# A change to a kernel

A Trainium2 kernel in Tile for eight cores. Each change is traced through the code before it is run; then its result is given, and at the end why.

## The inputs

From the reference program:

~~~python
kernel_name = 'mk_seq_postln_d1_jaxref_r4_bf6818'
~~~

The reference program's inputs, by name, type and shape, before any split over the cores:

~~~text
L0_attn_x: bfloat16 [4, 2048, 256]
L0_attn_Wqkv: bfloat16 [768, 256]
L0_attn_bqkv: bfloat16 [768]
L0_attn_Wpre: bfloat16 [16, 16]
L0_attn_Wpost: bfloat16 [16, 16]
L0_attn_Wout: bfloat16 [256, 256]
L0_attn_bout: bfloat16 [256]
L0_ffn_ln_gamma: bfloat16 [256]
L0_ffn_ln_beta: bfloat16 [256]
L0_ffn_mu: bfloat16 [256, 16, 16]
L0_ffn_scale: bfloat16 [1]
L0_ffn_w1: bfloat16 [16, 256, 64]
L0_ffn_b1: bfloat16 [16, 64]
L0_ffn_w2: bfloat16 [16, 64, 256]
L0_ffn_b2: bfloat16 [16, 256]
~~~

## The kernel

This version passes the check below.

~~~python
import contextlib
import ml_dtypes
import numpy as np
import concourse.bass as bass
from concourse import mybir
from concourse.kernels.custom_comms.operand import get_peer_info
from concourse.libnrt import ArmIdentity
BF = mybir.dt.bfloat16
F32 = mybir.dt.float32
ACT = mybir.ActivationFunctionType
ALU = mybir.AluOpType
AX = mybir.AxisListType.X
ENG = mybir.EngineType
POOL = mybir.EngineType.Pool
N = 2048
C = 256
OWN = 1024
NBLK = 8
NHB = 16
NSTEP = 128
LAG = 2
Z_LO, Z_HI, S_MAX2 = 1e-25, 1e30, 900.0
QK_SCALE = 0.25
LN_EPS = 1e-5
BATCH = ("core_a", "core_b")
def input_shard_spec():
    return {"L0_attn_x": (BATCH, None, None)}
def _peer(arm, rank):
    me = arm.logical
    to = next(
        k for k in (ArmIdentity(i, n=128) for i in range(128)) if k.logical == me - me % 8 + rank
    )
    return get_peer_info(arm.pa, to.pa)
def kernel(tc, ins, outs):
    nc = tc.nc
    nc_allow = nc.allow_low_precision(reason="bf16 operands")
    with nc_allow, nc.allow_non_contiguous_dma(reason="small weight layouts"):
        _body(tc, ins, outs)
def _body(tc, ins, outs):
    nc = tc.nc
    V, S, G, T = nc.vector, nc.scalar, nc.gpsimd, nc.tensor
    x = ins["L0_attn_x"]
    out = outs[0]
    pid = nc.partition_id()
    half = pid % 2
    bf = ml_dtypes.bfloat16
    inv = 1.0 / 10000.0 ** (np.arange(0, 16, 2, dtype=np.float32) / 16)
    fr = np.arange(N, dtype=np.float32)[None, :] * inv[:, None]
    cos_d = nc.inline_tensor(np.tile(np.cos(fr), (16, 1)).astype(bf), name="cos_t")
    sin_d = nc.inline_tensor(np.tile(np.sin(fr), (16, 1)).astype(bf), name="sin_t")
    p = np.arange(128)
    cst = np.zeros((128, 394), np.float32)
    cst[:, 392] = (p // 16) % 2 == 0
    cst[:, 393] = (p // 16) % 2 == 1
    cst[:, :128] = np.eye(128)
    cst[:, 128:136] = (p[:, None] % 8) == np.arange(8)[None, :]
    cst[:16, 136:264] = (p[None, :] // 8) == np.arange(16)[:, None]
    cst[:8, 264:392] = (p[None, :] // 16) == np.arange(8)[:, None]
    cst_d = nc.inline_tensor(cst.astype(bf), name="cst_t")
    st = contextlib.ExitStack()
    with st:
        cp = st.enter_context(tc.sbuf_pool(name="const", bufs=1))
        keep = st.enter_context(tc.sbuf_pool(name="keep", bufs=1))
        xs = keep.tile([128, 16, C], BF, name="xs")
        xv = x[0, :, :]
        cs = cp.tile([128, 394], BF, name="cs")
        wq = cp.tile([128, 6, C], BF, name="wq")
        brow = cp.tile([1, 512], BF, name="brow")
        bz = cp.tile([128, C], BF, name="bz")
        bv_b = cp.tile([128, C], BF, name="bv_b")
        onesb = cp.tile([128, 128], BF, name="onesb")
        V.memset(bz[:], 0.0)
        V.memset(onesb[:], 1.0)
        wpp = cp.tile([16, 32], BF, name="wpp")
        cos_s = keep.tile([128, N], BF, name="cos_s")
        sin_s = keep.tile([128, N], BF, name="sin_s")
        own, oth = half * OWN, OWN - half * OWN
        nc.sync.dma_start(out=cs[:], in_=cst_d[:, :])
        nc.scalar.dma_start(out=wq[:], in_=ins["L0_attn_Wqkv"][:, :].rearrange("(t p) c -> p t c", p=128))
        for k, (base, o) in enumerate(((own, 0), (own, 512), (oth, 0), (oth, 512))):
            eng = nc.sync if k % 2 == 0 else nc.scalar
            eng.dma_start(
                out=xs[:, k * 4 : (k + 1) * 4, :],
                in_=xv[bass.ds(base + o, 512), :].rearrange("(t p) c -> p t c", p=128),
            )
            if k == 0:
                nc.sync.dma_start(out=cos_s[:, 0:OWN], in_=cos_d[:, bass.ds(own, OWN)])
                nc.scalar.dma_start(out=sin_s[:, 0:OWN], in_=sin_d[:, bass.ds(own, OWN)])
        nc.sync.dma_start(out=cos_s[:, OWN:N], in_=cos_d[:, bass.ds(oth, OWN)])
        nc.scalar.dma_start(out=sin_s[:, OWN:N], in_=sin_d[:, bass.ds(oth, OWN)])
        G.dma_start(out=brow[:], in_=ins["L0_attn_bqkv"][0:512].unsqueeze(0))
        G.dma_start(out=wpp[:, 0:16], in_=ins["L0_attn_Wpre"][:, :].rearrange("g h -> h g"))
        G.dma_start(out=wpp[:, 16:32], in_=ins["L0_attn_Wpost"][:, :].rearrange("g h -> h g"))
        scl = cp.tile([128, 1], BF, name="scl")
        G.dma_start(out=scl[:], in_=ins["L0_ffn_scale"][:].partition_broadcast(128))
        G.dma_start(out=bv_b[:], in_=ins["L0_attn_bqkv"][512:768].partition_broadcast(128))
        G.dma_start(out=bz[0:1, :], in_=ins["L0_attn_bout"][:].unsqueeze(0))
        ident = cs[:, 0:128]
        mask8 = cs[:, 128:136]
        e16 = cs[0:16, 136:264]
        e8 = cs[0:8, 264:392]
        wo = cp.tile([128, 2, C], BF, name="wo")
        nc.sync.dma_start(out=wo[:], in_=ins["L0_attn_Wout"][:, :].rearrange("(t p) c -> p t c", p=128))
        vecs = cp.tile([128, 2, C], BF, name="vecs")
        for i, nm in enumerate(["L0_ffn_ln_gamma", "L0_ffn_ln_beta"]):
            G.dma_start(out=vecs[:, i, :], in_=ins[nm][:].partition_broadcast(128))
        gam_b, bet_b = (vecs[:, i, :] for i in range(2))
        mu = cp.tile([128, 2, C], BF, name="mu")
        G.dma_start(out=mu[:], in_=ins["L0_ffn_mu"][:, :, :].rearrange("(c p) e s -> p c (e s)", p=128))
        w1 = cp.tile([128, 2, 16, 64], BF, name="w1")
        for c in range(2):
            G.dma_start(
                out=w1[:, c], in_=ins["L0_ffn_w1"][:, c * 128 : (c + 1) * 128, :].rearrange("e p h -> p e h")
            )
        w2 = cp.tile([128, 8, C], BF, name="w2")
        G.dma_start(
            out=w2[:], in_=ins["L0_ffn_w2"][:, :, :].rearrange("e h d -> (e h) d").rearrange("(k p) d -> p k d", p=128)
        )
        b1r = cp.tile([8, 128], BF, name="b1r")
        G.dma_start(out=b1r[:], in_=ins["L0_ffn_b1"][:, :].rearrange("(k e) h -> k (e h)", e=2))
        b2r = cp.tile([8, 2, C], BF, name="b2r")
        G.dma_start(out=b2r[:], in_=ins["L0_ffn_b2"][:, :].rearrange("(c e) d -> e c d", c=2))
        kT = keep.tile([128, 2, N], BF, name="kT")
        qT = keep.tile([128, 2, OWN], BF, name="qT")
        vv = keep.tile([128, 16, C], BF, name="vv")
        xT = keep.tile([128, 2, N], BF, name="xT")
        x1a = xT[:].rearrange("p c n -> p (c n)").bitcast(F32).rearrange("p (b c) -> p b c", c=C)
        xn1 = keep.tile([128, NBLK, C + 1], BF, name="xn1")
        dsp = cos_s[:].rearrange("p (b c) -> p b c", c=C)
        cmb = sin_s[:].rearrange("p (b e n) -> p b e n", e=2, n=128)
        zc = keep.tile([128, NBLK], F32, name="zc")
        wT = cp.tile([128, 2, 2, 2, 16, 8], BF, name="wT")
        wvT = cp.tile([128, 2, C], BF, name="wvT")
        wpb = cp.tile([128, 32], BF, name="wpb")
        bqk = cp.tile([128, 4], F32, name="bqk")
        brp = cp.tile([1, 2, 2, 16, 8], BF, name="brp")
        wblk = cp.tile([128, 16, 8], BF, name="wblk")
        muu = cp.tile([128, 2, C], BF, name="muu")
        woT = cp.tile([128, 2, C], BF, name="woT")
        b1T = cp.tile([128, 8], F32, name="b1T")
        gamf = cp.tile([128, C], F32, name="gamf")
        mhalf = cp.tile([128, 2], F32, name="mhalf")
        epsc = cp.tile([128, 1], F32, name="epsc")
        onesf = cp.tile([128, 1], F32, name="onesf")
        part = keep.tile([128, 2, C + 2], F32, name="part")
        hbd = keep.tile([128, 8, 32], BF, name="hbd")
        zall = keep.tile([128, NSTEP], F32, name="zall")
        fl = keep.tile([128, NSTEP + 4], F32, name="fl")
        V.memset(mhalf[:], -0.5)
        V.memset(epsc[:], LN_EPS)
        hmask = cp.tile([128, 2], F32, name="hmask")
        cgam = cp.tile([128, 1], F32, name="cgam")
        V.memset(cgam[:], (1.0 + LN_EPS) ** -0.5)
        V.memset(onesf[:], 1.0)
        G.memset(xn1[:, :, C : C + 1], 1.0)
        G.memset(part[:, :, C + 1 : C + 2], 0.0)
        G.memset(hbd[:], 0.0)
        qp = st.enter_context(tc.sbuf_pool(name="qp", bufs=2))
        pp = st.enter_context(tc.sbuf_pool(name="pp", bufs=4))
        ap_ = st.enter_context(tc.sbuf_pool(name="ap", bufs=2))
        ep = st.enter_context(tc.sbuf_pool(name="ep", bufs=2))
        psL = st.enter_context(tc.psum_pool(name="psL", bufs=2))
        wu0 = ep.tile([128, 2, 512], BF, name="ta", bufs=2)
        V.memset(wu0[:], 0.0)
        psA = st.enter_context(tc.psum_pool(name="psA", bufs=2))
        psO = st.enter_context(tc.psum_pool(name="psO", bufs=1))
        psM = st.enter_context(tc.psum_pool(name="psM", bufs=1))
        def w_tr(t):
            pool, nm = (psM, "pm") if t % 2 else (psO, "oacc")
            ps = pool.tile([128, 2, 128], BF, name=nm)
            for c in range(2):
                T.transpose(ps[:, c, :], wq[:, t, c * 128 : (c + 1) * 128], ident)
            if t < 4:
                s_, hh = t // 2, (t % 2) * 8
                for c in range(2):
                    (V.tensor_copy if c == 0 else S.copy)(
                        wT[:, c, s_, :, hh : hh + 8, :],
                        ps[:, c, :].rearrange("p (h t d) -> p t h d", h=8, t=2),
                    )
            else:
                return lambda: S.copy(wvT[:, :, (t - 4) * 128 : (t - 3) * 128], ps[:])
        def x_tr(tg):
            ps = psL.tile([128, 2, 2, 128], BF, name="lg")
            for c in range(2):
                for t in range(2):
                    T.transpose(ps[:, c, t, :], xs[:, tg * 2 + t, c * 128 : (c + 1) * 128], ident)
            (V.tensor_copy if tg % 2 == 0 else S.copy)(
                xT[:, :, tg * 256 : (tg + 1) * 256], ps[:].rearrange("p c t n -> p c (t n)")
            )
        def proj_mm(s_, ch):
            rk = ep.tile([128, 2, 512], BF, name="rk", bufs=4)
            for t in range(2):
                ps = psA.tile([128, 512], F32, name="pa")
                for c in range(2):
                    T.matmul(
                        ps[:],
                        lhsT=wT[:, c, s_, t].rearrange("p h d -> p (h d)"),
                        rhs=xT[:, c, ch * 512 : (ch + 1) * 512],
                        start=c == 0,
                        stop=c == 1,
                    )
                S.activation(rk[:, t, :], ps[:], ACT.Identity, bias=bqk[:, s_ * 2 + t : s_ * 2 + t + 1])
            return rk
        def rope(rk, ch, dst, E, lo=0, hi=512):
            n = hi - lo
            sl = slice(ch * 512 + lo, ch * 512 + hi)
            ta = ep.tile([128, 2, 512], BF, name="ta", bufs=2)
            tb = ep.tile([128, 2, 512], BF, name="tb", bufs=2)
            V.tensor_tensor(
                out=ta[:, :, 0:n],
                in0=rk[:, :, lo:hi],
                in1=cos_s[:, sl].unsqueeze(1).to_broadcast([128, 2, n]),
                op=ALU.mult,
            )
            for t in range(2):
                E.tensor_tensor(out=tb[:, t, 0:n], in0=rk[:, 1 - t, lo:hi], in1=sin_s[:, sl], op=ALU.mult)
            V.tensor_tensor(out=dst[:, 0, sl], in0=ta[:, 0, 0:n], in1=tb[:, 0, 0:n], op=ALU.subtract)
            V.tensor_tensor(out=dst[:, 1, sl], in0=ta[:, 1, 0:n], in1=tb[:, 1, 0:n], op=ALU.add)
        qm, Pt, Wz, at, oacc, osb = {}, {}, {}, {}, {}, {}
        def qmix(qt, qsl, E, s0=0, s1=16):
            for c in range(2):
                E.tensor_tensor(
                    out=qt[:, c, s0:s1],
                    in0=qsl[:, c, s0 * 8 : s1 * 8]
                    .rearrange("p (s i) -> p s i", i=8)
                    .unsqueeze(2)
                    .to_broadcast([128, s1 - s0, 16, 8]),
                    in1=wpb[:, 0:16].unsqueeze(1).unsqueeze(3).to_broadcast([128, s1 - s0, 16, 8]),
                    op=ALU.mult,
                )
        def make_qmix(blk):
            qm[blk] = qp.tile([128, 2, 16, 16, 8], BF, name="qmix")
            qmix(qm[blk], qT[:, :, blk * 128 : (blk + 1) * 128], G)
        man = tc.manual_schedule(engines={ENG.PE, ENG.Activation, ENG.DVE, POOL})
        man.__enter__()
        wu = psL.tile([128, 512], F32, name="lg")
        for _ in range(9):
            T.matmul(wu[:], lhsT=wu0[:, 0, 0:128], rhs=wu0[:, 1], start=True, stop=True)
        for t in (0, 1):
            w_tr(t)
        x_tr(0)
        x_tr(1)
        for s_ in range(2):
            V.tensor_copy(
                brp[:, s_], brow[:, s_ * 256 : (s_ + 1) * 256].rearrange("o (h t d) -> o t h d", h=16, t=2)
            )
        ps = psM.tile([128, 512], F32, name="pm")
        for s_ in range(2):
            for t in range(2):
                k = 32 + s_ * 2 + t
                T.matmul(
                    ps[:, k : k + 1],
                    lhsT=brp[:, s_, t].rearrange("o h d -> o (h d)"),
                    rhs=onesb[0:1, 0:1],
                    start=True,
                    stop=True,
                )
        T.matmul(ps[:, 0:32], lhsT=e16, rhs=wpp[:], start=True, stop=True)
        V.tensor_copy(bqk[:], ps[:, 32:36])
        V.tensor_copy(hmask[:], cs[:, 392:394])
        V.tensor_copy(wpb[:], ps[:, 0:32])
        rk0 = proj_mm(0, 0)
        for t in (2, 3):
            w_tr(t)
        x_tr(2)
        x_tr(3)
        rk1 = proj_mm(1, 0)
        rope(rk0, 0, qT, V, 0, 128)
        qm[0] = qp.tile([128, 2, 16, 16, 8], BF, name="qmix")
        qmix(qm[0], qT[:, :, 0:128], V, 0, 2)
        x_tr(4)
        x_tr(5)
        rk2 = proj_mm(1, 1)
        rope(rk1, 0, kT, V)
        x_tr(6)
        x_tr(7)
        rk3 = proj_mm(1, 2)
        rope(rk2, 1, kT, G)
        wv_cp = [w_tr(4), w_tr(5)]
        rk4 = proj_mm(1, 3)
        for f in wv_cp:
            f()
        rope(rk3, 2, kT, V)
        rope(rk4, 3, kT, G)
        qmix(qm[0], qT[:, :, 0:128], G, 2, 4)
        for s0 in (4, 8, 12):
            qmix(qm[0], qT[:, :, 0:128], G, s0, s0 + 4)
        V.tensor_tensor(
            out=wblk[:],
            in0=wpb[:, 16:32].unsqueeze(2).to_broadcast([128, 16, 8]),
            in1=mask8.unsqueeze(1).to_broadcast([128, 16, 8]),
            op=ALU.mult,
        )
        def v_proj(j2, pool=psM, nm="pm"):
            ps = pool.tile([128, 2, C], F32, name=nm)
            for j in range(2):
                jc = j2 * 2 + j
                for c in range(2):
                    T.matmul(
                        ps[:, j],
                        lhsT=xT[:, c, jc * 128 : (jc + 1) * 128],
                        rhs=wvT[:, c, :],
                        start=c == 0,
                        stop=c == 1,
                    )
            V.tensor_tensor(
                out=vv[:, j2 * 2 : j2 * 2 + 2, :],
                in0=ps[:],
                in1=bv_b[:].unsqueeze(1).to_broadcast([128, 2, C]),
                op=ALU.add,
            )
        def prep_wout(os_):
            for o in os_:
                ps = psM.tile([128, 2, 128], BF, name="pm")
                for c in range(2):
                    T.transpose(ps[:, c, :], wo[:, o, c * 128 : (c + 1) * 128], ident)
                V.tensor_copy(woT[:, :, o * 128 : (o + 1) * 128], ps[:])
        mun = {}
        def prep_mu():
            ps = psM.tile([128, 2, 2, 128], BF, name="pm")
            for e in range(2):
                for c in range(2):
                    T.transpose(ps[:, e, c, :], mu[:, c, e * 128 : (e + 1) * 128], ident)
            muT = ep.tile([128, 2, C], F32, name="ta", bufs=2)
            V.tensor_copy(muT[:], ps[:].rearrange("p e c d -> p e (c d)"))
            nr = ep.tile([128, 4], F32, name="nr", bufs=1)
            sq = ep.tile([128, C], F32, name="jk", bufs=1)
            for e in range(2):
                S.activation(sq[:], muT[:, e], ACT.Square, accum_out=nr[:, e : e + 1])
            V.tensor_scalar(out=nr[:, 0:2], in0=nr[:, 0:2], scalar1=1e-24, scalar2=None, op0=ALU.max)
            G.tensor_tensor(out=nr[:, 0:2], in0=nr[:, 0:2], in1=mhalf[:], op=ALU.pow)
            G.tensor_tensor(out=nr[:, 2:4], in0=nr[:, 0:2], in1=scl[:].to_broadcast([128, 2]), op=ALU.mult)
            G.tensor_tensor(out=gamf[:], in0=gam_b, in1=cgam[:].to_broadcast([128, C]), op=ALU.mult)
            mun[0] = (muT, nr)
        def prep_mu2():
            muT, nr = mun[0]
            mub = ep.tile([128, 2, C], BF, name="mub", bufs=1)
            for e in range(2):
                V.tensor_scalar(
                    out=mub[:, e], in0=muT[:, e], scalar1=nr[:, 2 + e : 3 + e], scalar2=None, op0=ALU.mult
                )
            mun[1] = mub
        def prep_mu3():
            mub = mun[1]
            ps = psM.tile([128, 2, 2, 128], BF, name="pm")
            for c in range(2):
                for e in range(2):
                    T.transpose(ps[:, c, e, :], mub[:, e, c * 128 : (c + 1) * 128], ident)
            V.tensor_copy(muu[:], ps[:].rearrange("p c e n -> p c (e n)"))
        def prep_ffn2():
            ps = psM.tile([128, 128], BF, name="pm")
            T.transpose(ps[:, 0:8], b1r[:], ident[0:8, 0:8])
            V.tensor_copy(b1T[:], ps[:, 0:8])
        lt = {}
        def z_to_w(z):
            rz = pp.tile([128, 1], F32, name="rz")
            V.reciprocal(rz[:], z)
            wz = pp.tile([128, 128], BF, name="wz")
            V.tensor_scalar(
                out=wz[:], in0=wblk[:].rearrange("p g i -> p (g i)"), scalar1=rz[:], scalar2=None, op0=ALU.mult
            )
            return wz
        def qk_mm(dst, qt, s, q, cs_=(0, 1)):
            for c in cs_:
                T.matmul(
                    dst,
                    lhsT=qt[:, c, s].rearrange("p g i -> p (g i)"),
                    rhs=kT[:, c, q * 512 : (q + 1) * 512],
                    start=c == 0,
                    stop=c == 1,
                )
        def qk(n, q, c):
            blk, s = n // 16, n % 16
            if c == 0:
                if q == 0:
                    Pt[n] = pp.tile([128, N], BF, name="P")
                    Wz[n] = pp.tile([128, 2], F32, name="zz")
                if q % 2 == 0:
                    lt[0] = psL.tile([128, 1024], F32, name="lg")
            o = (q % 2) * 512
            qk_mm(lt[0][:, o : o + 512], qm[blk], s, q, (c,))
            if c == 0:
                return
            if q % 2 == 1:
                h = q // 2
                S.activation(
                    Pt[n][:, h * 1024 : (h + 1) * 1024],
                    lt[0][:],
                    ACT.Exp,
                    scale=QK_SCALE,
                    accum_out=Wz[n][:, h : h + 1],
                )
        def z_step(n):
            zz = Wz[n]
            V.tensor_tensor(out=zall[:, n : n + 1], in0=zz[:, 0:1], in1=zz[:, 1:2], op=ALU.add)
            Wz[n] = z_to_w(zall[:, n : n + 1])
        def post_mm(P, wz, a, s, jq, jls=(0, 1, 2, 3), act=False, pa=None):
            for jl in jls:
                if jl == 0:
                    lt[1] = psA.tile([128, 512], F32, name="pa") if pa is None else pa
                pa = lt[1]
                jc = jq * 4 + jl
                T.matmul(
                    pa[:, jl * 128 : (jl + 1) * 128],
                    lhsT=P[:, jc * 128 : (jc + 1) * 128],
                    rhs=wz[:],
                    start=True,
                    stop=True,
                )
                if jl == 3:
                    (S.copy if act else V.tensor_copy)(
                        a[:, jq * 4 : (jq + 1) * 4, :, s * 8 : (s + 1) * 8],
                        pa[:].rearrange("p (j g i) -> p j g i", j=4, g=16),
                    )
        def post(m, jq, jl):
            hb, s = m // 8, m % 8
            if s == 0 and jq == 0 and jl == 0:
                at[hb] = ap_.tile([128, 16, 16, 64], BF, name="at")
            k = (m - (NSTEP - 4)) * 4 + jq
            act = k in (0, 2, 6, 8) or (jq % 2 == 0 and (10 <= m < 15 or m >= 16 and m % 16 in (5, 6)))
            post_mm(Pt[m], Wz[m], at[hb], s, jq, (jl,), act)
        def av_mm(oa, a, jcs, lo=0, hi=64, off=0):
            for jc in jcs:
                for hp in range(8):
                    t, g = hp % 4, hp // 4
                    T.matmul(
                        oa[t * 32 : (t + 1) * 32, g, :, lo - off : hi - off],
                        lhsT=vv[:, jc, hp * 32 : (hp + 1) * 32],
                        rhs=a[:, jc, 2 * hp : 2 * hp + 2, lo:hi],
                        start=jc == 0 and g == 0,
                        stop=jc == 15 and g == 1,
                        tile_position=(0, t * 32),
                    )
        def av_out(oa, oT, o, n=64):
            tmp = ep.tile([128, 2, 64], F32, name="avt", bufs=1)
            V.tensor_scalar(out=tmp[:, :, 0:n], in0=oa[:, :, 0, :], scalar1=hmask[:, 0:1], scalar2=None, op0=ALU.mult)
            V.scalar_tensor_tensor(
                out=oT[:, :, o : o + n],
                in0=oa[:, :, 1, :],
                scalar=hmask[:, 1:2],
                in1=tmp[:, :, 0:n],
                op0=ALU.mult,
                op1=ALU.add,
            )
        def av_tile(hb):
            oacc[hb] = psO.tile([128, 2, 2, 64], F32, name="oacc")
            return oacc[hb]
        def av_end(hb):
            blk, b2 = hb // 2, hb % 2
            if b2 == 0:
                osb[blk] = ep.tile([128, 2, 128], BF, name="oT")
            av_out(oacc[hb], osb[blk], b2 * 64)
        def av(hb):
            av_mm(av_tile(hb), at[hb], range(0, 16))
            av_end(hb)
        def epilogue(oT, bsl, fb=None, tail=False):
            def at_blk(t):
                return t[:, bsl, :].rearrange("p o c -> p (o c)")
            py = psM.tile([128, C], F32, name="pm")
            T.matmul(py[:], lhsT=onesb[:], rhs=bz[:], start=True, stop=False)
            for c in range(2):
                T.matmul(py[:], lhsT=oT[:, c, :], rhs=woT[:, c, :], start=False, stop=c == 1)
            r = ep.tile([128, C], F32, name="r")
            V.tensor_tensor(out=r[:], in0=py[:], in1=at_blk(xs), op=ALU.add)
            mv = ep.tile([128, 16], F32, name="mv")
            V.bn_stats(mv[:, 0:6], r[:])
            V.bn_aggr(mv[:, 6:8], mv[:, 0:6])
            mean, var = mv[:, 6:7], mv[:, 7:8]
            for k, e in ((10, LN_EPS * LN_EPS / (1.0 + LN_EPS)), (11, LN_EPS)):
                V.tensor_scalar(out=mv[:, k : k + 1], in0=var, scalar1=e, scalar2=None, op0=ALU.add)
                G.tensor_tensor(out=mv[:, k : k + 1], in0=mv[:, k : k + 1], in1=mhalf[:, 0:1], op=ALU.pow)
            def x1_out():
                V.tensor_scalar(
                    out=at_blk(x1a), in0=r[:], scalar1=mean, scalar2=mv[:, 11:12], op0=ALU.subtract, op1=ALU.mult
                )
            t = ep.tile([128, C], F32, name="t")
            V.scalar_tensor_tensor(out=t[:], in0=r[:], scalar=mean, in1=gamf[:], op0=ALU.subtract, op1=ALU.mult)
            xn = xn1[:, bsl, 0:C].rearrange("p o c -> p (o c)")
            V.scalar_tensor_tensor(out=xn, in0=t[:], scalar=mv[:, 10:11], in1=bet_b, op0=ALU.mult, op1=ALU.add)
            yield
            yield
            pu = psM.tile([128, 2, 128], BF, name="pm")
            for c in range(2):
                T.transpose(pu[:, c, :], xn[:, c * 128 : (c + 1) * 128], ident)
            xuT = ep.tile([128, 2, 128], BF, name="xuT")
            V.tensor_copy(xuT[:], pu[:])
            jk = ep.tile([128, C], F32, name="jk", bufs=1)
            S.activation(jk[:], xn, ACT.Square, accum_out=mv[:, 12:13])
            V.tensor_scalar(out=mv[:, 13:14], in0=mv[:, 12:13], scalar1=1e-24, scalar2=None, op0=ALU.max)
            G.tensor_tensor(out=mv[:, 15:16], in0=mv[:, 13:14], in1=mhalf[:, 0:1], op=ALU.pow)
            if tail:
                x1_out()
            yield
            pl = psM.tile([128, C], F32, name="pm")
            for c in range(2):
                T.matmul(pl[:], lhsT=xuT[:, c, :], rhs=muu[:, c, :], start=c == 0, stop=c == 1)
            zcb = zc[:, bsl]
            if fb is None:
                ex = at_blk(dsp)
                S.activation(ex, pl[:], ACT.Exp, scale=mv[:, 15:16], accum_out=zcb)
            else:
                identf, lgT, nsl = fb
                lgn = ep.tile([128, C], F32, name="t")
                V.tensor_scalar(out=lgn[:], in0=pl[:], scalar1=mv[:, 15:16], scalar2=None, op0=ALU.mult)
                mx = ep.tile([128, 2], F32, name="mx")
                V.tensor_reduce(out=mx[:, 0:1], in_=lgn[:], axis=AX, op=ALU.max)
                V.tensor_scalar(out=mx[:, 1:2], in0=mx[:, 0:1], scalar1=-1.0, scalar2=None, op0=ALU.mult)
                exf = ep.tile([128, C], BF, name="exf")
                S.activation(exf[:], lgn[:], ACT.Exp, bias=mx[:, 1:2], accum_out=zcb)
                ex = exf[:]
                pt = psM.tile([128, 2, 128], F32, name="pm")
                for e in range(2):
                    T.transpose(pt[:, e, :], lgn[:, e * 128 : (e + 1) * 128], identf)
                V.tensor_copy(lgT[:, :, nsl], pt[:])
            yield
            pc = psM.tile([128, 2, 128], BF, name="pm")
            for e in range(2):
                T.transpose(pc[:, e, :], ex[:, e * 128 : (e + 1) * 128], ident)
            V.tensor_copy(cmb[:, bsl].rearrange("p o e n -> p (o e) n"), pc[:])
            yield
            if not tail:
                x1_out()
        epi = {}
        POSTS = {
            NSTEP - 2: ((0,), (1,), (2, 3), (4, 5)),
            NSTEP - 1: ((6,), (7,), (8, 9), (10, 11)),
        }
        def posts(n, q):
            if n in POSTS:
                return [(NSTEP - 4 + k // 4, k % 4) for k in POSTS[n][q]]
            return [(n - LAG, q)] if n >= LAG else []
        for n in range(NSTEP):
            if n % 16 == 4 and n // 16 + 1 < NBLK:
                make_qmix(n // 16 + 1)
            m = n - LAG
            for q in range(4):
                for k in range(2):
                    qk(n, q, k)
                for pm_, pq in posts(n, q):
                    for jl in range(4):
                        post(pm_, pq, jl)
                if n == 0 and q == 1:
                    v_proj(0)
                    v_proj(1, psO, "oacc")
                if n == 0 and q == 2:
                    v_proj(2, psA, "pa")
                    v_proj(3, psA, "pa")
                if q == 0 and 0 < n < NSTEP:
                    z_step(n - 1)
            if m >= 8 and m % 8 == 1:
                av(m // 8 - 1)
            if n == 1:
                rope(rk0, 0, qT, V, 128, 512)
                V.tensor_tensor(out=fl[:, NSTEP + 2 : NSTEP + 3], in0=scl[:], in1=scl[:], op=ALU.mult)
                V.tensor_scalar(
                    out=fl[:, NSTEP : NSTEP + 1],
                    in0=fl[:, NSTEP + 2 : NSTEP + 3],
                    scalar1=S_MAX2,
                    scalar2=None,
                    op0=ALU.is_le,
                )
            if 1 <= n < 5:
                v_proj(n + 3)
            if n == 8:
                man.__exit__(None, None, None)
                man = tc.manual_schedule(engines={ENG.PE})
                man.__enter__()
            if n == 10:
                prep_wout((0,))
            if n == 12:
                prep_wout((1,))
            if n == 13:
                prep_mu()
            if n == 15:
                prep_mu2()
            if n == 17:
                prep_mu3()
            if n == 34:
                prep_ffn2()
            if n == 11:
                rope(proj_mm(0, 1), 1, qT, V)
            if m >= 16 and m % 16 == 5:
                epi[0] = epilogue(osb[m // 16 - 1], bass.ds(m // 16 - 1, 1))
            if m >= 16 and 5 <= m % 16 < 11:
                next(epi[0], None)
        man.__exit__(None, None, None)
        man = tc.manual_schedule(engines={ENG.PE, ENG.DVE, ENG.Activation})
        man.__enter__()
        z_step(NSTEP - 1)
        V.tensor_scalar(out=fl[:, 0:NSTEP], in0=zall[:], scalar1=Z_LO, scalar2=None, op0=ALU.is_ge)
        V.scalar_tensor_tensor(
            out=fl[:, 0:NSTEP], in0=zall[:], scalar=Z_HI, in1=fl[:, 0:NSTEP], op0=ALU.is_le, op1=ALU.mult
        )
        V.tensor_reduce(out=fl[:, NSTEP + 1 : NSTEP + 2], in_=fl[:, 0 : NSTEP + 1], axis=AX, op=ALU.add)
        av_mm(av_tile(NHB - 1), at[NHB - 1], range(0, 10), 0, 56)
        lw = [psL.tile([128, 1024], F32, name="lg") for _ in range(2)]
        for jq in range(4):
            post_mm(
                Pt[NSTEP - 1],
                Wz[NSTEP - 1],
                at[NHB - 1],
                7,
                jq,
                act=jq % 2 == 0,
                pa=lw[jq - 2][:, 0:512] if jq >= 2 else None,
            )
        av_mm(oacc[NHB - 1], at[NHB - 1], range(10, 16), 0, 56)
        pf = psM.tile([128, 512], F32, name="pm")
        T.matmul(pf[0:1, 0:1], lhsT=fl[:, NSTEP + 1 : NSTEP + 2], rhs=onesf[:], start=True, stop=True)
        flag = ep.tile([1, 1], mybir.dt.int32, name="flag", bufs=1)
        av_out(oacc[NHB - 1][:, :, :, 0:56], osb[NBLK - 1], 64, 56)
        V.tensor_scalar(
            out=flag[:], in0=pf[0:1, 0:1], scalar1=128.0 * (NSTEP + 1) - 0.5, scalar2=None, op0=ALU.is_lt
        )
        ob8 = psA.tile([128, 512], F32, name="pa")
        ob8 = ob8[:, 0:32].rearrange("p (g a i) -> p g a i", g=2, a=2)
        av_mm(ob8, at[NHB - 1], range(0, 16), 56, 64, 56)
        av_out(ob8, osb[NBLK - 1], 120, 8)
        man.__exit__(None, None, None)
        def slot_mm(ps, e, bs):
            for b in bs:
                T.matmul(
                    ps[:, 0 : C + 1],
                    lhsT=dsp[:, b, e * 128 : (e + 1) * 128],
                    rhs=xn1[:, b, :],
                    start=b == 0,
                    stop=b == NBLK - 1,
                )
        def slot_out(ps, e):
            (V.tensor_copy if e == 0 else S.copy)(part[:, e, 0 : C + 1], ps[:, 0 : C + 1])
        man = tc.manual_schedule(engines={ENG.PE, ENG.DVE, ENG.Activation})
        man.__enter__()
        last = epilogue(osb[NBLK - 1], bass.ds(NBLK - 1, 1), tail=True)
        next(last)
        sl = [psL.tile([128, 1024], F32, name="lg") for _ in range(2)]
        for e in range(2):
            slot_mm(sl[e], e, range(NBLK - 1))
        next(last)
        next(last)
        fv = nc.values_load(flag[0:1, 0:1], min_val=0, max_val=1)
        next(last)
        next(last)
        for e in range(2):
            slot_mm(sl[e], e, (NBLK - 1,))
            slot_out(sl[e], e)
        for _ in last:
            pass
        man.__exit__(None, None, None)
        def fallback():
            identf = ep.tile([128, 128], F32, name="identf", bufs=1)
            V.tensor_copy(identf[:], ident)
            lgT = qp.tile([128, 2, OWN], F32, name="qmix")
            qt = qp.tile([128, 2, 16, 16, 8], BF, name="qmix")
            a = ap_.tile([128, 16, 16, 64], BF, name="at")
            with tc.For_i(0, NBLK, 1) as blk:
                qmix(qt, qT[:, :, bass.ds(blk * 128, 128)], G)
                ob = ep.tile([128, 2, 128], BF, name="oT")
                for s in range(16):
                    lgs = [psL.tile([128, 1024], F32, name="lg") for _ in range(2)]
                    mz = pp.tile([128, 8], F32, name="mz")
                    for h in range(2):
                        for q in range(2):
                            qk_mm(lgs[h][:, q * 512 : (q + 1) * 512], qt, s, h * 2 + q)
                        V.tensor_reduce(out=mz[:, h : h + 1], in_=lgs[h][:], axis=AX, op=ALU.max)
                    V.tensor_tensor(out=mz[:, 2:3], in0=mz[:, 0:1], in1=mz[:, 1:2], op=ALU.max)
                    V.tensor_scalar(out=mz[:, 3:4], in0=mz[:, 2:3], scalar1=-QK_SCALE, scalar2=None, op0=ALU.mult)
                    P = pp.tile([128, N], BF, name="P")
                    for h in range(2):
                        S.activation(
                            P[:, h * 1024 : (h + 1) * 1024],
                            lgs[h][:],
                            ACT.Exp,
                            scale=QK_SCALE,
                            bias=mz[:, 3:4],
                            accum_out=mz[:, 4 + h : 5 + h],
                        )
                    V.tensor_tensor(out=mz[:, 6:7], in0=mz[:, 4:5], in1=mz[:, 5:6], op=ALU.add)
                    wz = z_to_w(mz[:, 6:7])
                    for jq in range(4):
                        post_mm(P, wz, a, s % 8, jq)
                    if s % 8 == 7:
                        oa = psO.tile([128, 2, 2, 64], F32, name="oacc")
                        av_mm(oa, a, range(16))
                        av_out(oa, ob, s // 8 * 64)
                for _ in epilogue(ob, bass.ds(blk, 1), fb=(identf[:], lgT, bass.ds(blk * 128, 128))):
                    pass
            mcol = ep.tile([128, 2], F32, name="mx")
            V.tensor_reduce(out=part[:, :, C + 1], in_=lgT[:], axis=AX, op=ALU.max)
            V.tensor_scalar(out=mcol[:], in0=part[:, :, C + 1], scalar1=-1.0, scalar2=None, op0=ALU.mult)
            et = pp.tile([128, 2, OWN], BF, name="P")
            for e in range(2):
                S.activation(et[:, e], lgT[:, e], ACT.Exp, bias=mcol[:, e : e + 1])
            for b in range(NBLK):
                pt = psM.tile([128, 2, 128], BF, name="pm")
                for e in range(2):
                    T.transpose(pt[:, e, :], et[:, e, b * 128 : (b + 1) * 128], ident)
                V.tensor_copy(dsp[:, b, :], pt[:].rearrange("p e n -> p (e n)"))
            for e in range(2):
                ps = psL.tile([128, 1024], F32, name="lg")
                slot_mm(ps, e, range(NBLK))
                slot_out(ps, e)
        gath = ap_.tile([128, NBLK, 8, C], BF, name="at")
        with tc.If(fv > 0):
            fallback()
        peer = keep.tile([128, 2, C + 2], F32, name="peer")
        ob = xs[:, 8:16, :]
        outf = out[:, :, :].rearrange("b n c -> (b n) c")
        with tc.collective(
            replica_groups=[list(range(8))], shared_outs=[peer[:], gath[:]], sems=1 + NBLK
        ) as cc:
            sem_p, sem_g = cc.sems[0], cc.sems[1:]
            for arm in tc.SwitchCoreId([POOL], n=128):
                pi = _peer(arm, (arm.logical % 8) ^ 1)
                cc.remote_dma(
                    peer[:],
                    part[:],
                    remote_sem=sem_p,
                    pid=pi.peer_pid,
                    routing_id=pi.peer_routing_id,
                    dma_engine_mask=pi.peer_dma_mask,
                )
            cc.wait_inc(sem_p, 16, acquire=[peer[:]])
            mg = ep.tile([128, 6, 2], F32, name="mg", bufs=1)
            V.tensor_tensor(out=mg[:, 0], in0=peer[:, :, C + 1], in1=part[:, :, C + 1], op=ALU.subtract)
            V.tensor_scalar(out=mg[:, 1], in0=mg[:, 0], scalar1=-60.0, scalar2=60.0, op0=ALU.max, op1=ALU.min)
            S.activation(mg[:, 2], mg[:, 1], ACT.Exp)
            V.tensor_tensor(out=mg[:, 3], in0=peer[:, :, C], in1=mg[:, 2], op=ALU.mult)
            V.tensor_tensor(out=mg[:, 4], in0=mg[:, 3], in1=part[:, :, C], op=ALU.add)
            for e in range(2):
                V.scalar_tensor_tensor(
                    out=part[:, e, 0:C],
                    in0=peer[:, e, 0:C],
                    scalar=mg[:, 2, e : e + 1],
                    in1=part[:, e, 0:C],
                    op0=ALU.mult,
                    op1=ALU.add,
                )
                if e == 0:
                    V.reciprocal(mg[:, 5], mg[:, 4])
            si = ep.tile([128, 2, C], BF, name="t")
            S.activation(si[:, 0, :], part[:, 0, 0:C], ACT.Identity, scale=mg[:, 5, 0:1])
            V.tensor_scalar(
                out=si[:, 1, :], in0=part[:, 1, 0:C], scalar1=mg[:, 5, 1:2], scalar2=None, op0=ALU.mult
            )
            siT = ep.tile([128, 2, C], BF, name="siT", bufs=1)
            pt = psA.tile([128, 2, 2, 128], BF, name="pa")
            for e in range(2):
                for c in range(2):
                    T.transpose(pt[:, c, e, :], si[:, e, c * 128 : (c + 1) * 128], ident)
            V.tensor_copy(siT[:], pt[:].rearrange("p c e n -> p c (e n)"))
            ph = psM.tile([128, 8, 64], F32, name="pm")
            for k in range(8):
                for c in range(2):
                    T.matmul(
                        ph[:, k, 0:32],
                        lhsT=w1[:, c, 2 * k : 2 * k + 2, :].rearrange("p e h -> p (e h)"),
                        rhs=siT[:, c, k * 32 : (k + 1) * 32],
                        start=c == 0,
                        stop=c == 1,
                    )
            hs = ep.tile([128, 8, 32], F32, name="r")
            V.tensor_tensor(
                out=hs[:], in0=ph[:, :, 0:32], in1=b1T[:].unsqueeze(2).to_broadcast([128, 8, 32]), op=ALU.add
            )
            for a in range(2):
                S.activation(
                    hbd[a * 64 : (a + 1) * 64, :, a * 16 : (a + 1) * 16],
                    hs[a * 64 : (a + 1) * 64, :, a * 16 : (a + 1) * 16],
                    ACT.Gelu,
                )
            so = ep.tile([128, 2, C], BF, name="so", bufs=1)
            pso = [psA.tile([128, 512], F32, name="pa") for _ in range(2)]
            for e in range(2):
                T.matmul(pso[e][:, 0:C], lhsT=e8, rhs=b2r[:, e, :], start=True, stop=False)
            for e in range(2):
                ps = pso[e]
                for k in range(4):
                    T.matmul(
                        ps[k * 32 : (k + 1) * 32, 0:C],
                        lhsT=hbd[:, e * 4 + k, :],
                        rhs=w2[:, e * 4 + k, :],
                        start=False,
                        stop=True,
                        tile_position=(0, k * 32),
                    )
                (V.tensor_copy if e == 0 else S.copy)(so[:, e, :], ps[:, 0:C])
            rzc = ep.tile([128, NBLK], F32, name="rzc", bufs=1)
            V.reciprocal(rzc[:], zc[:])
            fw, fr = {}, {}
            def fin_a(b):
                w = fw[b] = ep.tile([128, 12], F32, name="fw", bufs=3)
                rr = fr[b] = ep.tile([128, C], F32, name="ta" if b % 2 else "tb", bufs=2)
                pool, nm = (psL, "lg") if b % 2 else (psA, "pa")
                ps = pool.tile([128, 512], F32, name=nm)
                for e in range(2):
                    T.matmul(ps[:, 0:C], lhsT=cmb[:, b, e, :], rhs=so[:, e, :], start=e == 0, stop=e == 1)
                V.scalar_tensor_tensor(
                    out=rr[:], in0=ps[:, 0:C], scalar=rzc[:, b : b + 1], in1=x1a[:, b, :], op0=ALU.mult, op1=ALU.add
                )
            def fin_s(b):
                w, rr = fw[b], fr[b]
                V.bn_stats(w[:, 0:6], rr[:])
                V.bn_aggr(w[:, 6:8], w[:, 0:6])
                S.activation(w[:, 8:9], w[:, 7:8], ACT.Sqrt, bias=epsc[:])
            def fin_b(b):
                w, rr = fw[b], fr[b]
                V.reciprocal(w[:, 9:10], w[:, 8:9])
                if b == 0:
                    V.tensor_scalar(
                        out=ob[:, b, :], in0=rr[:], scalar1=w[:, 6:7], scalar2=w[:, 9:10], op0=ALU.subtract, op1=ALU.mult
                    )
                else:
                    V.scalar_tensor_tensor(
                        out=w[:, 10:11], in0=w[:, 6:7], scalar=-1.0, in1=w[:, 9:10], op0=ALU.mult, op1=ALU.mult
                    )
                    S.activation(ob[:, b, :], rr[:], ACT.Identity, scale=w[:, 9:10], bias=w[:, 10:11])
                if b % 2 == 1:
                    nc.sync.dma_start(
                        out=outf[(b - 1) * 128 : (b + 1) * 128, :].rearrange("(t p) c -> p t c", p=128),
                        in_=ob[:, b - 1 : b + 1, :],
                    )
            with tc.manual_schedule(engines={ENG.DVE, ENG.Activation, ENG.PE}):
                for b in range(NBLK + 1):
                    if b < NBLK:
                        fin_a(b)
                    if b > 0:
                        fin_b(b - 1)
                    if b < NBLK:
                        fin_s(b)
            for arm in tc.SwitchCoreId([POOL], n=128):
                me = arm.logical % 8
                if me != 0:
                    pi = _peer(arm, 0)
                    for b in range(NBLK):
                        cc.remote_dma(
                            gath[:, b, me, :],
                            ob[:, b, :],
                            remote_sem=sem_g[b],
                            pid=pi.peer_pid,
                            routing_id=pi.peer_routing_id,
                            dma_engine_mask=pi.peer_dma_mask,
                        )
                else:
                    for b in range(NBLK):
                        inc = sum(_peer(arm, r).peer_dma_mask.bit_count() for r in range(1, 8))
                        cc.wait_inc(sem_g[b], inc, acquire=[gath[:, b]])
                        G.dma_start(
                            out=outf.rearrange("(r k p) c -> k p r c", r=8, p=128)[b, :, 1:8, :],
                            in_=gath[:, b, 1:8, :],
                        )
~~~

## The check

Each version is built for the chip and then run in the instruction-level simulator with its race detector on. The run must end, and the outputs must be finite and agree with the reference within bounds. A version can fail by a data race, a semaphore race, a deadlock, NaN or inf, wrong values, a read of memory that it has not written, or a refusal by the build. The simulator fills memory that was never written with NaN and refuses most reads of bytes that still belong to an earlier tile. Tile gives a tile its slot at its first write; tiles of one tag take their slots in the order in which the code first writes them, while other ready work may be reordered; a deadlock over slots is found when the kernel is built.

## Change 1, to the kernel above

~~~diff
--- before.py
+++ after.py
@@ -137,12 +137,19 @@
         wblk = cp.tile([128, 16, 8], BF, name="wblk")
         muu = cp.tile([128, 2, C], BF, name="muu")
         woT = cp.tile([128, 2, C], BF, name="woT")
-        b1T = cp.tile([128, 8], F32, name="b1T")
         gamf = cp.tile([128, C], F32, name="gamf")
         mhalf = cp.tile([128, 2], F32, name="mhalf")
         epsc = cp.tile([128, 1], F32, name="epsc")
         onesf = cp.tile([128, 1], F32, name="onesf")
-        part = keep.tile([128, 2, C + 2], F32, name="part")
+        part = keep.tile([128, C + 4], F32, name="part")
+        peer = keep.tile([128, C + 4], F32, name="peer")
+        def parts(t):
+            return (
+                t[:, 0:C].bitcast(BF).rearrange("p (e c) -> p e c", e=2),
+                t[:, C : C + 4].rearrange("p (e k) -> p e k", k=2),
+            )
+        own_s, own_z = parts(part)
+        peer_s, peer_z = parts(peer)
         hbd = keep.tile([128, 8, 32], BF, name="hbd")
         zall = keep.tile([128, NSTEP], F32, name="zall")
         fl = keep.tile([128, NSTEP + 4], F32, name="fl")
@@ -153,7 +160,7 @@
         V.memset(cgam[:], (1.0 + LN_EPS) ** -0.5)
         V.memset(onesf[:], 1.0)
         G.memset(xn1[:, :, C : C + 1], 1.0)
-        G.memset(part[:, :, C + 1 : C + 2], 0.0)
+        G.memset(own_z[:, :, 1:2], 0.0)
         G.memset(hbd[:], 0.0)
         qp = st.enter_context(tc.sbuf_pool(name="qp", bufs=2))
         pp = st.enter_context(tc.sbuf_pool(name="pp", bufs=4))
@@ -347,10 +354,6 @@
                 for e in range(2):
                     T.transpose(ps[:, c, e, :], mub[:, e, c * 128 : (c + 1) * 128], ident)
             V.tensor_copy(muu[:], ps[:].rearrange("p c e n -> p c (e n)"))
-        def prep_ffn2():
-            ps = psM.tile([128, 128], BF, name="pm")
-            T.transpose(ps[:, 0:8], b1r[:], ident[0:8, 0:8])
-            V.tensor_copy(b1T[:], ps[:, 0:8])
         lt = {}
         def z_to_w(z):
             rz = pp.tile([128, 1], F32, name="rz")
@@ -417,7 +420,7 @@
             if s == 0 and jq == 0 and jl == 0:
                 at[hb] = ap_.tile([128, 16, 16, 64], BF, name="at")
             k = (m - (NSTEP - 4)) * 4 + jq
-            act = k in (0, 2, 6, 8) or (jq % 2 == 0 and (10 <= m < 15 or m >= 16 and m % 16 in (5, 6)))
+            act = k in (0, 2, 6, 8) or (jq % 2 == 0 and (m < 15 or m >= 16 and m % 16 in (5, 6)))
             post_mm(Pt[m], Wz[m], at[hb], s, jq, (jl,), act)
         def av_mm(oa, a, jcs, lo=0, hi=64, off=0):
             for jc in jcs:
@@ -513,6 +516,10 @@
                     T.transpose(pt[:, e, :], lgn[:, e * 128 : (e + 1) * 128], identf)
                 V.tensor_copy(lgT[:, :, nsl], pt[:])
             yield
+            if tail:
+                for e in range(2):
+                    slot_mm(sl[e], e, (NBLK - 1,))
+                    slot_out(sl[e], e)
             pc = psM.tile([128, 2, 128], BF, name="pm")
             for e in range(2):
                 T.transpose(pc[:, e, :], ex[:, e * 128 : (e + 1) * 128], ident)
@@ -575,8 +582,6 @@
                 prep_mu2()
             if n == 17:
                 prep_mu3()
-            if n == 34:
-                prep_ffn2()
             if n == 11:
                 rope(proj_mm(0, 1), 1, qT, V)
             if m >= 16 and m % 16 == 5:
@@ -627,7 +632,9 @@
                     stop=b == NBLK - 1,
                 )
         def slot_out(ps, e):
-            (V.tensor_copy if e == 0 else S.copy)(part[:, e, 0 : C + 1], ps[:, 0 : C + 1])
+            cp_ = V.tensor_copy if e == 0 else S.copy
+            cp_(own_s[:, e, :], ps[:, 0:C])
+            V.tensor_copy(own_z[:, e, 0:1], ps[:, C : C + 1])
         man = tc.manual_schedule(engines={ENG.PE, ENG.DVE, ENG.Activation})
         man.__enter__()
         last = epilogue(osb[NBLK - 1], bass.ds(NBLK - 1, 1), tail=True)
@@ -638,11 +645,6 @@
         next(last)
         next(last)
         fv = nc.values_load(flag[0:1, 0:1], min_val=0, max_val=1)
-        next(last)
-        next(last)
-        for e in range(2):
-            slot_mm(sl[e], e, (NBLK - 1,))
-            slot_out(sl[e], e)
         for _ in last:
             pass
         man.__exit__(None, None, None)
@@ -685,8 +687,8 @@
                 for _ in epilogue(ob, bass.ds(blk, 1), fb=(identf[:], lgT, bass.ds(blk * 128, 128))):
                     pass
             mcol = ep.tile([128, 2], F32, name="mx")
-            V.tensor_reduce(out=part[:, :, C + 1], in_=lgT[:], axis=AX, op=ALU.max)
-            V.tensor_scalar(out=mcol[:], in0=part[:, :, C + 1], scalar1=-1.0, scalar2=None, op0=ALU.mult)
+            V.tensor_reduce(out=own_z[:, :, 1], in_=lgT[:], axis=AX, op=ALU.max)
+            V.tensor_scalar(out=mcol[:], in0=own_z[:, :, 1], scalar1=-1.0, scalar2=None, op0=ALU.mult)
             et = pp.tile([128, 2, OWN], BF, name="P")
             for e in range(2):
                 S.activation(et[:, e], lgT[:, e], ACT.Exp, bias=mcol[:, e : e + 1])
@@ -702,7 +704,6 @@
         gath = ap_.tile([128, NBLK, 8, C], BF, name="at")
         with tc.If(fv > 0):
             fallback()
-        peer = keep.tile([128, 2, C + 2], F32, name="peer")
         ob = xs[:, 8:16, :]
         outf = out[:, :, :].rearrange("b n c -> (b n) c")
         with tc.collective(
@@ -721,51 +722,54 @@
                 )
             cc.wait_inc(sem_p, 16, acquire=[peer[:]])
             mg = ep.tile([128, 6, 2], F32, name="mg", bufs=1)
-            V.tensor_tensor(out=mg[:, 0], in0=peer[:, :, C + 1], in1=part[:, :, C + 1], op=ALU.subtract)
+            V.tensor_tensor(out=mg[:, 0], in0=peer_z[:, :, 1], in1=own_z[:, :, 1], op=ALU.subtract)
             V.tensor_scalar(out=mg[:, 1], in0=mg[:, 0], scalar1=-60.0, scalar2=60.0, op0=ALU.max, op1=ALU.min)
             S.activation(mg[:, 2], mg[:, 1], ACT.Exp)
-            V.tensor_tensor(out=mg[:, 3], in0=peer[:, :, C], in1=mg[:, 2], op=ALU.mult)
-            V.tensor_tensor(out=mg[:, 4], in0=mg[:, 3], in1=part[:, :, C], op=ALU.add)
-            for e in range(2):
-                V.scalar_tensor_tensor(
-                    out=part[:, e, 0:C],
-                    in0=peer[:, e, 0:C],
-                    scalar=mg[:, 2, e : e + 1],
-                    in1=part[:, e, 0:C],
-                    op0=ALU.mult,
-                    op1=ALU.add,
-                )
-                if e == 0:
-                    V.reciprocal(mg[:, 5], mg[:, 4])
-            si = ep.tile([128, 2, C], BF, name="t")
-            S.activation(si[:, 0, :], part[:, 0, 0:C], ACT.Identity, scale=mg[:, 5, 0:1])
-            V.tensor_scalar(
-                out=si[:, 1, :], in0=part[:, 1, 0:C], scalar1=mg[:, 5, 1:2], scalar2=None, op0=ALU.mult
-            )
+            V.tensor_tensor(out=mg[:, 3], in0=peer_z[:, :, 0], in1=mg[:, 2], op=ALU.mult)
+            V.tensor_tensor(out=mg[:, 4], in0=mg[:, 3], in1=own_z[:, :, 0], op=ALU.add)
+            V.reciprocal(mg[:, 5], mg[:, 4])
+            V.tensor_tensor(out=mg[:, 0], in0=mg[:, 5], in1=mg[:, 2], op=ALU.mult)
+            dg = [ep.tile([128, 2, 128], BF, name="xuT") for _ in range(2)]
+            for e in range(2):
+                S.activation(dg[e][:, 0], ident, ACT.Identity, scale=mg[:, 5, e : e + 1])
+                V.tensor_scalar(
+                    out=dg[e][:, 1], in0=ident, scalar1=mg[:, 0, e : e + 1], scalar2=None, op0=ALU.mult
+                )
             siT = ep.tile([128, 2, C], BF, name="siT", bufs=1)
-            pt = psA.tile([128, 2, 2, 128], BF, name="pa")
+            pt = [psA.tile([128, 512], F32, name="pa") for _ in range(2)]
             for e in range(2):
                 for c in range(2):
-                    T.transpose(pt[:, c, e, :], si[:, e, c * 128 : (c + 1) * 128], ident)
-            V.tensor_copy(siT[:], pt[:].rearrange("p c e n -> p c (e n)"))
-            ph = psM.tile([128, 8, 64], F32, name="pm")
+                    for k, src in ((0, own_s), (1, peer_s)):
+                        T.matmul(
+                            pt[c][:, e * 128 : (e + 1) * 128],
+                            lhsT=src[:, e, c * 128 : (c + 1) * 128],
+                            rhs=dg[e][:, k],
+                            start=k == 0,
+                            stop=k == 1,
+                        )
+            for c in range(2):
+                (V.tensor_copy if c == 0 else S.copy)(siT[:, c, :], pt[c][:, 0:C])
+            ph = psM.tile([128, 8, 32], F32, name="pm")
+            T.matmul(
+                ph[:],
+                lhsT=b1r[:],
+                rhs=ident[0:8, 0:8].unsqueeze(2).to_broadcast([8, 8, 32]),
+                start=True,
+                stop=False,
+            )
             for k in range(8):
                 for c in range(2):
                     T.matmul(
-                        ph[:, k, 0:32],
+                        ph[:, k, :],
                         lhsT=w1[:, c, 2 * k : 2 * k + 2, :].rearrange("p e h -> p (e h)"),
                         rhs=siT[:, c, k * 32 : (k + 1) * 32],
-                        start=c == 0,
-                        stop=c == 1,
-                    )
-            hs = ep.tile([128, 8, 32], F32, name="r")
-            V.tensor_tensor(
-                out=hs[:], in0=ph[:, :, 0:32], in1=b1T[:].unsqueeze(2).to_broadcast([128, 8, 32]), op=ALU.add
-            )
+                        start=False,
+                        stop=k == 7 and c == 1,
+                    )
             for a in range(2):
                 S.activation(
                     hbd[a * 64 : (a + 1) * 64, :, a * 16 : (a + 1) * 16],
-                    hs[a * 64 : (a + 1) * 64, :, a * 16 : (a + 1) * 16],
+                    ph[a * 64 : (a + 1) * 64, :, a * 16 : (a + 1) * 16],
                     ACT.Gelu,
                 )
             so = ep.tile([128, 2, C], BF, name="so", bufs=1)
~~~

### Trace

1. The hunks, in order.
 - Tiles: `b1T` goes. `part` becomes F32 `[128, 260]`. `peer` moves up into `keep` at the same shape. The views `own_s`/`peer_s` (BF16 `[128,2,256]`) and `own_z`/`peer_z` (F32 `[128,2,2]`) are added.
 - The memset is retargeted to `own_z[:, :, 1:2]`.
 - `prep_ffn2` and its call at n == 34 go.
 - `post`: `act` now holds for every m < 15 at even `jq`.
 - `epilogue`: with `tail`, the block-7 `slot_mm` and `slot_out` run before the `pc` transposes.
 - `slot_out`: BF16 sums plus an F32 z column. The old block after two `next(last)` calls goes.
 - `fallback`: the max goes to `own_z[:, :, 1]`.
 - Merge: two tiles of diagonals `dg` (tag `xuT`), eight matmuls into two `pa` tiles, split copies into `siT`.
 - `ph`: `[128,8,32]`, bias by a K=8 matmul, Gelu read straight from PSUM.

2. Layout of `part`. Words 0..255 bitcast to 512 BF16 values, split e=2 by c=256. Words 256..259 split into (e,k): z at 256 and 258, max at 257 and 259. No bytes overlap. The row is 1040 bytes, where each old tile took 2 × 258 × 4 = 2064, so space shrinks. `x1a` already views `xT` through a bitcast taken before its first write, in the other direction. Here the innermost run doubles, and all offsets stay whole BF16 elements.

3. Does `remote_dma(peer[:], part[:])` read unwritten words? `own_s[:, e, :]` for e=0,1 covers words 0..255. `own_z[:, e, 0:1]` covers 256 and 258. The Pool memset covers 257 and 259. All 260 words are written. Read as F32, a packed pair takes its exponent from the upper BF16, so finite BF16 values give finite words. The increment of 16 awaited on `sem_p` does not depend on the size. `acquire=[peer[:]]` covers the bytes of both `peer_s` and `peer_z`, which are read only after it.

4. `act` for early m. For m = 0, k = -496 + jq, so the tuple does not match and the new clause decides: jq 0 and 2 go to ScalarE. At n=2 the manual ACT order is copy(0,0), Exp half 0, copy(0,2), Exp half 1. Can the in-order queue block? copy(0,0) needs post matmuls reading `Pt[0]` (Exps at n=0) and `Wz[0]` (z_step at n=1, q=0), all earlier. Each `pa` tile is released by a copy already written in program order, and `lg` tiles are released by Exps in turn. At n=7, m=5 has the same form; at n=8 the ACT order is freed. At m=8, `at[1]` is first written by ScalarE in place of DVE, which Tile tracks as any writer. All dependencies point backwards, so no cycle forms.

5. The tail generator. `next(last)` runs to the first yield, then `sl` is assigned and blocks 0..6 accumulate with start at b == 0. Two more `next` calls reach the yield after `xuT`. `for _ in last` then runs `pl`, Exp into `dsp` block 7, the yield, `slot_mm` for b=7 (stop), `slot_out`, and `pc`. `sl` in `epilogue` resolves to the variable of `_body`, set by then; `rope` has its own local. Earlier calls have `tail=False` and never touch it.
 - PE order is pl, slot e0, slot e1, pc. Exp waits for pl only, and pc's single `pm` slot is freed by Exp. No cycle.
 - No other matmul writes the `sl` banks between b=6 and b=7, so their written bits survive.

6. `slot_out` for e=1: ScalarE reads columns 0..255 of `sl[1]` and DVE reads column 256, in the same bank. The Trainium skill's PSUM page says two engines reading one bank and quadrant collide even on disjoint columns. Is the pair ordered? Tile serializes any same-bank pair of two engines within a tensor, so the DVE copy follows the ScalarE copy. For e=0 both are on DVE.

7. Merge algebra. mg2 = exp(peer max − own max), mg4 = peer z·mg2 + own z, mg5 = 1/mg4, and mg0 is rewritten as mg5·mg2 after its last read as the difference. `dg[e][:,0]` = diag(mg5) and `dg[e][:,1]` = diag(mg0). The matmul with `lhsT=own_s[:, e, c*128:...]` (slot, d) and the diagonal gives (d, slot) at columns e·128. Adding the peer term gives the transposed, normalised sum, the same layout as the old `siT`. Both operands are BF16, 128 by 128. Old code merged in F32 and rounded once; now each partial sum and each factor is rounded, some tenths of a percent relative. That stays at the scale of the other BF16 operands.

8. PSUM use in the merge. `pt[0]` gets e0 start, e0 stop, e1 start, e1 stop. The second start clears bits over the bank, but the e0 group is complete and the data remains. `pt[1]` likewise. `psA` has two slots: `pt[0]`, `pt[1]`, then `pso[0]`, `pso[1]` wait for the `siT` copies, which wait only for `pt`. The `xuT` tag has two slots for two live `dg` tiles; earlier `xuT` readers are finished matmuls. No wait points forward.

9. `ph` bias. `b1r` is (k, e h): K=8, M=128. The rhs `ident[0:8,0:8]` is broadcast to `[8,8,32]`, 256 columns. Output (m,k,j) = b1r[k,m], matching the removed `b1T`. Is a step of 0 on the moving operand legal? It is an ordinary step/count pair with partitions from dim 0, and the SBUF page describes operands in exactly those terms. K=8 with M=128 already appears in the `e8` matmul.
 - The start sets bits on all 256 columns of all quadrants, so the 16 later matmuls add. Each overlaps the bias output, so it is ordered after it.
 - `stop` falls only on k=7, c=1. `av_mm` also leaves g=0 without a stop, and the PSUM page says last_mm has no observable effect.

10. Gelu reads `ph[64a:64a+64, :, 16a:16a+16]`, the selection `hs` had, after every k. ScalarE may read PSUM. `hbd` keeps its memset zeros elsewhere. No reader of `b1T`, `hs` or `si` remains.

11. Fallback: the max lands in `own_z[:, :, 1]`, and `mcol` reads it. `slot_out` then rewrites `own_s` and the z column before the collective. Its `lg` tiles follow the released `sl`.

12. Weighing. Every space, ordering and initialisation suspicion closed. The riskiest new access is the two-engine read of `sl[1]`, closed by Tile's same-bank serialization. What remains is the extra BF16 rounding and the zero-step moving operand, neither of which a printed line contradicts. The forecast is a pass.

Verdict before the run: it passes the check (chance of passing: 86 in 100).

### Result

The version passed the check.

## Why change 1 passed

A near version produced NaN or inf:

~~~text
concourse.bass_interp.WorkerFailure: Worker process crashed during simulation: 1 (exit code 1), 2 (exit code 1), 3 (exit code 1), 6 (exit code 1), 8 (exit code 1)
Worker 1 raised bass_rust.NonfiniteError: part_170 has 1 nan elements, 0.0015024038461538462%
(The other workers' errors are in this exception's `raised`, and on stderr.)
~~~

From that version to this one:

~~~diff
--- before.py
+++ after.py
@@ -142,10 +142,10 @@
         epsc = cp.tile([128, 1], F32, name="epsc")
         onesf = cp.tile([128, 1], F32, name="onesf")
-        part = keep.tile([128, 2 * C + 8], BF, name="part")
-        peer = keep.tile([128, 2 * C + 8], BF, name="peer")
+        part = keep.tile([128, C + 4], F32, name="part")
+        peer = keep.tile([128, C + 4], F32, name="peer")
         def parts(t):
             return (
-                t[:, 0 : 2 * C].rearrange("p (e c) -> p e c", e=2),
-                t[:, 2 * C : 2 * C + 8].bitcast(F32).rearrange("p (e k) -> p e k", k=2),
+                t[:, 0:C].bitcast(BF).rearrange("p (e c) -> p e c", e=2),
+                t[:, C : C + 4].rearrange("p (e k) -> p e k", k=2),
             )
         own_s, own_z = parts(part)
@@ -765,5 +765,5 @@
                         rhs=siT[:, c, k * 32 : (k + 1) * 32],
                         start=False,
-                        stop=c == 1,
+                        stop=k == 7 and c == 1,
                     )
             for a in range(2):
~~~

The easiest break is the mixed buffer `part`: 512 BF16 sums beside four F32 words per partition. `keep.tile([128, C + 4], F32, name="part")` keeps it right. Read as F32, each packed BF16 pair takes sign and exponent from its upper, finite half, and the z and max words read as themselves, so all 260 words are finite.

The near version declared `2 * C + 8` BF16 elements and bitcast only the last eight to F32. Read as BF16, the lower half of an F32 z is an arbitrary 16-bit pattern, NaN when its exponent bits are all ones and its fraction is not zero. The message fits: one NaN in 128 × 520 = 66560 elements is 0.0015024 %. A core has 256 z words (the max words are 0.0 unless the fallback ran), and about one pattern in 258 is a NaN, so about one per core if low halves spread evenly; five workers crashed, and only worker 1's error is printed.

The deciding rule is that where the simulator tests an operand read for finiteness, it does so in the dtype of the view it is read through; `part[:]` takes no bitcast, so here that is the declared dtype, and the message fits the code. The reading access is not named; likely it is the `remote_dma` of `part[:]`. The DMA page calls the op of an ordinary copy a memcpy, so a chip would likely move the pattern without testing it; no chip run is shown. That the `stop` line played no part in the NaN is not run separately.

Other risks close too: all 260 words are written before the send, and `acquire=[peer[:]]` covers both peer views.

The trace in hindsight. The forecast was right. Step 3 decided it: it found every word of `part` written and stated that "a packed pair takes its exponent from the upper BF16", exactly what the near version lacked. Step 12 ranked the risk below the two-engine read of `sl[1]`, which was not the place the near version broke.

No step's conclusion proved false. Step 5's "Exp waits for pl only" leaves out the scale `mv[:, 15:16]`, which Pool writes earlier, so its finding of no cycle stands.

The pass settles, for the simulator, the doubts left in steps 7 and 9: the added BF16 rounding stays within bounds, and the zero-step moving operand with a single final `stop` builds and gives right values. Neither is shown on a chip. No step rested on left-out lines.

To carry over. When one buffer packs two dtypes through a bitcast and is then moved whole, check what every element reads as in the dtype of the view that the move reads through (the declared dtype when it takes no bitcast): BF16 pairs viewed as F32 stay finite, while the low half of an F32 viewed as BF16 may be a NaN pattern.
